# A change to a kernel

A Trainium2 kernel in Tile for eight cores. Each change is traced through the code before it is run; then its result is given, and at the end why.

## The inputs

From the reference program:

~~~python
kernel_name = 'mk_cond_resid_d2_seqx_r2_6c9119'
~~~

The reference program's inputs, by name, type and shape, before any split over the cores:

~~~text
x: bfloat16 [8, 1024, 512]
cond_1024: bfloat16 [8, 512]
L0_cond_base_up: bfloat16 [512, 512]
L0_cond_base_down: bfloat16 [512, 512]
L0_cond_ln_gamma: bfloat16 [512]
L0_cond_ln_beta: bfloat16 [512]
L0_cond_W1: bfloat16 [512, 512]
L0_cond_bias1: bfloat16 [512]
L0_cond_W2: bfloat16 [512, 16384]
L0_cond_bias2: bfloat16 [16384]
L1_cond_Wx: bfloat16 [512, 2048]
L1_cond_Wh: bfloat16 [512, 2048]
L1_cond_b: bfloat16 [2048]
~~~

## The kernel

This version passes the check below.

~~~python
import concourse.bass as bass
from concourse import mybir
from concourse.masks import make_identity
from concourse.kernels.custom_comms.mesh import tile_mesh_allgather_device, tile_mesh_alltoall_device
from concourse.libnrt import PhysicalAddress, get_dma_mask_from_physical, logical_to_physical_core_id
BF = mybir.dt.bfloat16
F32 = mybir.dt.float32
I32 = mybir.dt.int32
ACT = mybir.ActivationFunctionType
ALU = mybir.AluOpType
GROUPS = [list(range(8))]
T, D, NB, BL = 1024, 512, 4, 256
LAST = 3
FILL = (11, 1, 2)
PICK = 16
WINDOWS = ((0, (256, 256)), (512, (256, 256)))
CHECK = 768
LAG = 1
TOL = 2.0 ** -7
EIGHT = ("core_a", "core_b", "hbm")
def input_shard_spec():
    return {
        "x": (EIGHT, None, None),
        "L0_cond_W2": (None, EIGHT),
        "L0_cond_bias2": (EIGHT,),
    }
def kernel(tc, ins, outs):
    nc = tc.nc
    out = outs[0]
    pe, act, dve, pool = nc.tensor, nc.scalar, nc.vector, nc.gpsimd
    pid = nc.scalar.partition_id()
    def after(later, earlier):
        tc.add_manual_dep(later.ins, earlier.ins.name,
                          mybir.DependencyInfo(mybir.DependencyClass.Sync, mybir.DependencyReason.DATA),
                          reason="load order")
    with (
        tc.sbuf_pool(name="keep", bufs=1) as keep,
        tc.psum_pool(name="pz", bufs=3) as pz,
        tc.psum_pool(name="pm", bufs=2) as pm,
    ):
        ident = keep.tile([128, 128], BF, name="ident")
        make_identity(nc, ident[:])
        consts = keep.tile([128, 32], F32, name="consts")
        Wx = keep.tile([128, 4, 2048], BF, name="Wx")
        Wh = keep.tile([128, 4, 2048], BF, name="Wh")
        x1T = keep.tile([128, 4, T], BF, name="x1T")
        xz = keep.tile([128, 4, 4, T], BF, name="xz")
        H = [keep.tile([128, 4, T + 1], BF, name=f"H{i}") for i in range(2)]
        cend = keep.tile([128, 4], F32, name="cend")
        dmax = keep.tile([128, 4 * NB], F32, name="dmax")
        bad = keep.tile([128, 4 + 4 * NB], BF, name="bad")
        cfull = keep.tile([128, 4, 2 * BL + 1], F32, name="cfull")
        ramp = keep.tile([128, 2 * BL], F32, name="ramp")
        pool.memset(dmax[:], 0.0)
        pool.memset(bad[:], 0.0)
        pool.memset(cfull[:, :, 0], 0.0)
        pool.iota(ramp[:], pattern=[[1, 2 * BL]], base=1, channel_multiplier=0, allow_small_or_imprecise_dtypes=True)
        ones = keep.tile([128, 128], BF, name="ones")
        pool.memset(ones[:], 1.0)
        with tc.sbuf_pool(name="early", bufs=1) as early:
            x = early.tile([128, 8, D], BF, name="x")
            xv = ins["x"][0, :, :].rearrange("(a p) d -> p a d", p=128)
            bd = early.tile([128, 4, D], BF, name="bd")
            W1 = early.tile([128, 4, D], BF, name="W1")
            W2 = early.tile([128, 2, 4, 1024], BF, name="W2")
            bu = early.tile([128, 4, D], BF, name="bu")
            w2v = ins["L0_cond_W2"][:, :].rearrange("(k p) (b n) -> p b k n", p=128, b=2)
            cond = early.tile([8, D], BF, name="cond")
            rows = [early.tile([n, 128], BF, name=f"rows{n}") for n in (8, 4, 20)]
            bias2 = early.tile([128, 2, 8], BF, name="bias2")
            nc.sync.dma_start(out=cond[:], in_=ins["cond_1024"][:, :])
            for t, i, n, name in ((0, 0, 4, "L0_cond_ln_gamma"), (0, 4, 4, "L0_cond_ln_beta"), (1, 0, 4, "L0_cond_bias1"),
                                  (2, 0, 16, "L1_cond_b")):
                nc.scalar.dma_start(out=rows[t][i:i + n, :], in_=ins[name][:].rearrange("(a p) -> a p", p=128))
            nc.scalar.dma_start(out=bias2[:], in_=ins["L0_cond_bias2"][:].rearrange("(b p r) -> p b r", b=2, p=128))
            nc.scalar.dma_start(
                out=rows[2][16:20, :],
                in_=ins["cond_1024"][bass.ds(pid, 1), :].rearrange("o (a p) -> (o a) p", p=128),
            )
            nc.sync.dma_start(out=x[:, 0:4, :], in_=xv[:, 0:4, :])
            nc.sync.dma_start(out=bd[:], in_=ins["L0_cond_base_down"][:, :].rearrange("(k p) n -> p k n", p=128))
            nc.sync.dma_start(out=W1[:], in_=ins["L0_cond_W1"][:, :].rearrange("(k p) n -> p k n", p=128))
            for i in range(4):
                if i == 3:
                    nc.sync.dma_start(out=x[:, 4:8, :], in_=xv[:, 4:8, :])
                b, kk = i // 2, i % 2
                nc.sync.dma_start(out=W2[:, b, 2 * kk:2 * kk + 2, :], in_=w2v[:, b, 2 * kk:2 * kk + 2, :])
            nc.sync.dma_start(out=bu[:], in_=ins["L0_cond_base_up"][:, :].rearrange("(k p) n -> p k n", p=128))
            warm = early.tile([128, 1], F32, name="warm")
            blank = early.tile([128, 512], BF, name="blank")
            rstd = early.tile([8, 1], F32, name="rstd")
            pool.memset(rstd[:], -0.5)
            with tc.manual_schedule(engines={mybir.EngineType.PE, mybir.EngineType.DVE, mybir.EngineType.Activation}):
                dve.memset(blank[:], 0.0)
                dve.memset(warm[:], 0.0)
                act.activation(out=warm[:], in_=warm[:], func=ACT.Gelu)
                pb = pz.tile([128, 512], F32, name="pblank", tag="z")
                def fill(n, dst=None):
                    for _ in range(n):
                        pe.matmul(pb[:] if dst is None else dst, lhsT=blank[:, :128], rhs=blank[:], start=True, stop=True)
                fill(FILL[0])
                st = early.tile([8, 6], F32, name="st")
                mv = early.tile([8, 2], F32, name="mv")
                veps = early.tile([8, 1], F32, name="veps")
                cn = early.tile([8, D], BF, name="cn")
                dve.bn_stats(out=st[:], in_=cond[:])
                dve.bn_aggr(out=mv[:], in_=st[:])
                dve.tensor_scalar(out=veps[:], in0=mv[:, 1:2], scalar1=1e-5, scalar2=None, op0=ALU.add)
                pool.tensor_tensor(out=rstd[:], in0=veps[:], in1=rstd[:], op=ALU.pow)
                dve.tensor_scalar(out=cn[:], in0=cond[:], scalar1=mv[:, 0:1], scalar2=rstd[:], op0=ALU.subtract, op1=ALU.mult)
                pc = pm.tile([128, 64], BF, name="pc", tag="pm")
                pcn = pc[:, 32:64].rearrange("p (k s) -> p k s", k=4)
                for k in range(4):
                    pe.transpose(pcn[:, k, :], cn[:, k * 128:(k + 1) * 128], ident[:8, :8])
                xT = early.tile([128, 4, T], BF, name="xT")
                midT = early.tile([128, 4, T], BF, name="midT")
                half = [slice(0, 512), slice(512, T)]
                def flip_x(h, k, pt):
                    for a in range(4):
                        pe.transpose(pt[:, a * 128:(a + 1) * 128], x[:, 4 * h + a, k * 128:(k + 1) * 128], ident[:])
                def keep_x(h, k, pt):
                    if k == 3 or (k == 1 and h):
                        act.copy(out=xT[:, k, half[h]], in_=pt[:])
                    else:
                        dve.tensor_copy(out=xT[:, k, half[h]], in_=pt[:])
                for kk in range(2):
                    pt = pz.tile([128, 2, 1024], BF, name="ptx", tag="z")
                    for k in range(2):
                        flip_x(0, 2 * kk + k, pt[:, k, 0:512])
                    for k in range(2):
                        keep_x(0, 2 * kk + k, pt[:, k, 0:512])
                pmid, pairs = {}, {}
                def pair(m, h):
                    z = pz.tile([128, 2, 512], F32, name="zd", tag="z")
                    pairs[m, h] = z
                    return z[:, 0, :], z[:, 1, :]
                def down(dst, m, h):
                    for k in range(4):
                        pe.matmul(dst, lhsT=bd[:, k, m * 128:(m + 1) * 128], rhs=xT[:, k, half[h]], start=k == 0, stop=False)
                    pmid[m, h] = dst
                def up(m, h):
                    pe.matmul(pmid[m, h], lhsT=fac[:, 3, m * 128:(m + 1) * 128], rhs=u[:, half[h]], start=False, stop=True)
                def mid(m, h):
                    up(m, h)
                    up(m + 1, h)
                    act.activation(out=midT[:, m:m + 2, half[h]], in_=pairs[m, h][:], func=ACT.Gelu)
                a0, a1 = pair(0, 0)
                down(a0, 0, 0)
                pe.transpose(pc[:, 20:28], rows[0][:], ident[:8, :8])
                pe.transpose(pc[:, 16:20], rows[1][:], ident[:4, :4])
                dve.tensor_copy(out=consts[:, 16:28], in_=pc[:, 16:28])
                down(a1, 1, 0)
                cs = early.tile([128, 4, 8], F32, name="cs")
                cT = early.tile([128, 4, 8], BF, name="cT")
                wide = lambda c0: consts[:, c0:c0 + 4].unsqueeze(2).to_broadcast([128, 4, 8])
                dve.tensor_tensor(out=cs[:], in0=pcn, in1=wide(20), op=ALU.mult)
                dve.tensor_tensor(out=cT[:], in0=cs[:], in1=wide(24), op=ALU.add)
                ph = pm.tile([128, 4, 8], F32, name="ph", tag="pm")
                for m in range(4):
                    for k in range(4):
                        pe.matmul(ph[:, m, :], lhsT=W1[:, k, m * 128:(m + 1) * 128], rhs=cT[:, k, :], start=k == 0, stop=k == 3)
                hs = early.tile([128, 4, 8], F32, name="hs")
                hT = early.tile([128, 4, 8], BF, name="hT")
                dve.tensor_tensor(out=hs[:], in0=ph[:], in1=wide(16), op=ALU.add)
                act.activation(out=hT[:], in_=hs[:], func=ACT.Gelu)
                w2s = early.tile([128, 2, 8, 8], F32, name="w2s")
                pw = pm.tile([128, 2, 2, 8, 8], F32, name="pw", tag="pm")
                def second(b, kk):
                    for r in range(8):
                        for k in range(2):
                            pe.matmul(pw[:, b, kk, r, :], lhsT=W2[:, b, 2 * kk + k, r:r + 1017:8], rhs=hT[:, 2 * kk + k, :],
                                      start=k == 0, stop=k == 1)
                c0, c1 = pair(2, 0)
                down(c0, 2, 0)
                second(0, 0)
                pr = c1.bitcast(BF)[:, 0:20]
                pe.transpose(pr, rows[2][:], ident[:20, :20])
                dve.tensor_copy(out=consts[:, 0:16], in_=pr[:, 0:16])
                for i in range(2):
                    dve.tensor_copy(out=H[i][:, :, 0], in_=pr[:, 16:20])
                e0, e1 = pair(0, 1)
                fill(FILL[1], e0)
                second(0, 1)
                down(c1, 3, 0)
                fill(FILL[2], e0)
                second(1, 0)
                early_x = [z.bitcast(BF)[:, 0:512] for z in (e0, e1)]
                for k in range(2):
                    flip_x(1, k, early_x[k])
                for k in range(2):
                    keep_x(1, k, early_x[k])
                pt = pm.tile([128, 512], BF, name="pt", tag="pm")
                flip_x(1, 2, pt[:])
                keep_x(1, 2, pt[:])
                second(1, 1)
                pt = pm.tile([128, 512], BF, name="pt", tag="pm")
                flip_x(1, 3, pt[:])
                keep_x(1, 3, pt[:])
                dve.tensor_tensor(out=w2s[:], in0=pw[:, :, 0], in1=bias2[:].unsqueeze(3).to_broadcast([128, 2, 8, 8]), op=ALU.add)
                wsend = early.tile([128, 8, 16], BF, name="wsend")
                wready = dve.tensor_tensor(out=wsend[:].rearrange("p s (b r) -> p b r s", b=2), in0=pw[:, :, 1], in1=w2s[:], op=ALU.add)
                wrecv = early.tile([128, 8, 16], BF, name="wrecv")
                tile_mesh_alltoall_device(tc, wrecv[:], wsend[:], "R p S f -> S p R f", replica_groups=GROUPS)
                for dst, name in ((Wx, "L1_cond_Wx"), (Wh, "L1_cond_Wh")):
                    wv = ins[name][:, :].rearrange("(k p) n -> p k n", p=128)
                    for k in range(4):
                        ld = nc.sync.dma_start(out=dst[:, k, :], in_=wv[:, k, :])
                        after(ld, wready)
                low = lambda kind, db: wrecv[:, kind * 2 + db // 2, (db % 2) * 8:(db % 2) * 8 + 8]
                fac = early.tile([8, 4, D], BF, name="fac")
                u = early.tile([8, T], BF, name="u")
                def flip(kind, dst):
                    for db in range(4):
                        pe.transpose(dst[:, db * 128:(db + 1) * 128], low(kind, db), ident[:])
                def project(h, copy):
                    pu = pm.tile([128, 512], F32, name="puu", tag="pm")
                    for k in range(4):
                        pe.matmul(pu[:8, :], lhsT=low(2, k), rhs=xT[:, k, half[h]], start=k == 0, stop=k == 3)
                    copy(out=u[:, half[h]], in_=pu[:8, :])
                Wu = early.tile([128, 4, D], BF, name="Wu")
                def fold(k):
                    pu = pm.tile([128, D], F32, name="pu", tag="pm")
                    pe.matmul(pu[:], lhsT=fac[:, 1, k * 128:(k + 1) * 128], rhs=fac[:, 0, :], start=True, stop=False)
                    for q in range(4):
                        pe.matmul(pu[:, q * 128:(q + 1) * 128], lhsT=bu[:, q, k * 128:(k + 1) * 128], rhs=ident[:], start=False, stop=q == 3)
                    dve.tensor_copy(out=Wu[:, k, :], in_=pu[:])
                down(e0, 0, 1)
                pf = pm.tile([8, 2, D], BF, name="pf", tag="pm")
                flip(3, pf[:, 0, :])
                flip(0, pf[:, 1, :])
                dve.tensor_copy(out=fac[:, 3, :], in_=pf[:, 0, :])
                act.copy(out=fac[:, 0, :], in_=pf[:, 1, :])
                project(0, dve.tensor_copy)
                down(e1, 1, 1)
                pf = pm.tile([8, 2, D], BF, name="pf", tag="pm")
                flip(1, pf[:, 0, :])
                act.copy(out=fac[:, 1, :], in_=pf[:, 0, :])
                project(1, dve.tensor_copy)
                mid(0, 0)
                fold(0)
                mid(2, 0)
                fold(1)
                mid(0, 1)
                d0, d1 = pair(2, 1)
                down(d0, 2, 1)
                fold(2)
                down(d1, 3, 1)
                fold(3)
                mid(2, 1)
                act.activation(out=warm[:], in_=warm[:], func=ACT.Sigmoid)
                for h in range(2):
                    for m in range(4):
                        pt = pm.tile([128, 512], F32, name="pout", tag="pm")
                        for k in range(4):
                            pe.matmul(pt[:], lhsT=Wu[:, k, m * 128:(m + 1) * 128], rhs=midT[:, k, half[h]], start=k == 0, stop=k == 3)
                        dve.scalar_tensor_tensor(out=x1T[:, m, half[h]], in0=xT[:, m, half[h]], scalar=2.0, in1=pt[:],
                                                 op0=ALU.mult, op1=ALU.add)
        with tc.sbuf_pool(name="work", bufs=3) as work:
            cprev = {}
            moved = work.tile([128, 4, 2 * BL], BF, name="moved", bufs=1)
            recv = work.tile([128, NB, 8, 1024], BF, name="recv", bufs=1)
            def gates(zi, zf, zo, zg, n, eng=pool):
                sf = work.tile([128, BL], F32, name="sf")[:, :n]
                act.activation(out=sf, in_=zf, func=ACT.Sigmoid)
                si = work.tile([128, BL], BF, name="si")[:, :n]
                act.activation(out=si, in_=zi, func=ACT.Sigmoid)
                tg = work.tile([128, BL], BF, name="tg")[:, :n]
                act.activation(out=tg, in_=zg, func=ACT.Tanh)
                ig = work.tile([128, BL], BF, name="ig")[:, :n]
                eng.tensor_tensor(out=ig, in0=si, in1=tg, op=ALU.mult)
                so = work.tile([128, BL], BF, name="so")[:, :n]
                act.activation(out=so, in_=zo, func=ACT.Sigmoid)
                return sf, ig, so
            def window(t0):
                return max((ws, ws + sum(sizes)) for ws, sizes in WINDOWS if ws <= t0)
            def state(u, sf, ig, so):
                m, t0, n, p, sm = u
                ws, we = window(t0)
                l0 = t0 - ws
                t = slice(t0 + 1, t0 + n + 1)
                if p == LAST:
                    c = cfull[:, m, l0 + 1:l0 + n + 1]
                    if t0 and l0 == 0:
                        dve.tensor_copy(out=cfull[:, m, 0:1], in_=cend[:, m:m + 1])
                else:
                    c = work.tile([128, BL], F32, name="c", bufs=6)[:, :n]
                init = cfull[:, m, l0:l0 + 1] if p > LAST and t0 == CHECK else 0.0 if t0 == 0 else cend[:, m:m + 1] if l0 == 0 else cprev[m]
                dve.tensor_tensor_scan(out=c, data0=sf, data1=ig, initial=init, op0=ALU.mult, op1=ALU.add)
                cprev[m] = c[:, n - 1:n]
                if p == LAST and t0 + n == we < T:
                    dve.tensor_copy(out=cend[:, m:m + 1], in_=c[:, n - 1:n])
                tch = work.tile([128, BL], BF, name="tch")[:, :n]
                act.activation(out=tch, in_=c, func=ACT.Tanh)
                src = H[(p + 1) % 2][:, m, t]
                dst = H[p % 2][:, m, t] if p <= LAST else work.tile([128, BL], BF, name="hn")[:, :n]
                eng = dve if p >= LAST and t0 >= CHECK else pool
                eng.tensor_tensor(out=dst, in0=so, in1=tch, op=ALU.mult)
                if p >= LAST:
                    if sm is not None:
                        dve.tensor_tensor(out=sm[:, m, :], in0=dst, in1=x1T[:, m, t0:t0 + n], op=ALU.add)
                    if p == LAST and t0 >= CHECK:
                        return
                    df = work.tile([128, BL], BF, name="df")[:, :n]
                    dve.tensor_tensor(out=df, in0=dst, in1=src, op=ALU.subtract)
                    if p == LAST:
                        act.activation(out=df, in_=df, func=ACT.Square)
                        dve.tensor_scalar(out=moved[:, m, l0:l0 + n], in0=df, scalar1=TOL * TOL, scalar2=None, op0=ALU.is_gt)
                    else:
                        j = m * NB + l0 // 128 % 2
                        dve.tensor_reduce(out=dmax[:, j:j + 1], in_=df, axis=mybir.AxisListType.X, op=ALU.max, apply_absolute_value=True)
                        dve.tensor_scalar(out=bad[:, 4 + j:5 + j], in0=dmax[:, j:j + 1], scalar1=TOL, scalar2=None, op0=ALU.is_gt)
            def verify(ws, n, slot):
                key = work.tile([128, 2 * BL], F32, name="key", bufs=1)[:, :n - 1]
                top = work.tile([128, PICK], F32, name="top", bufs=1)
                idx = work.tile([128, PICK], I32, name="idx", bufs=1)
                xg = work.tile([128, 4, 4, PICK], F32, name="xg", bufs=1)
                cg = work.tile([128, 4, PICK, 2], F32, name="cg", bufs=1)
                hg = work.tile([128, 4, PICK, 2], BF, name="hg", bufs=1)
                def pick():
                    cnt = pm.tile([128, 2 * BL], F32, name="cnt", tag="pm")
                    for k in range(4):
                        pe.matmul(cnt[:, :n], lhsT=ones[:], rhs=moved[:, k, :n], start=k == 0, stop=k == 3)
                    dve.scalar_tensor_tensor(out=key, in0=cnt[:, :n - 1], scalar=0.5, in1=ramp[:, :n - 1],
                                             op0=ALU.is_gt, op1=ALU.mult)
                    for r in range(0, PICK, 8):
                        dve.max(out=top[:, r:r + 8], in_=key)
                        dve.match_replace(out=key, in_to_replace=top[:, r:r + 8], in_values=key, imm_value=0.0)
                    dve.tensor_scalar(out=idx[:], in0=top[:], scalar1=1.0, scalar2=0.0, op0=ALU.subtract, op1=ALU.max)
                def fetch(i0, k):
                    _, at = nc.values_load_multi_w_load_instructions(
                        idx[0:1, i0:i0 + k], engines=[mybir.EngineType.Pool], min_val=0, max_val=n - 2,
                        skip_runtime_bounds_check_because="entries of ramp less one, clamped at 0 just above")
                    for i, r in enumerate(at, i0):
                        pool.tensor_copy(out=xg[:, :, :, i:i + 1], in_=xz[:, :, :, bass.ds(r + (ws + 1), 1)])
                        pool.tensor_copy(out=cg[:, :, i, :], in_=cfull[:, :, bass.ds(r + 1, 2)])
                        pool.tensor_copy(out=hg[:, :, i, :], in_=H[LAST % 2][:, :, bass.ds(r + (ws + 1), 2)])
                def judge():
                    z = pm.tile([128, 4, 4, PICK], F32, name="zv", tag="pm")
                    for m in range(4):
                        for g in range(4):
                            for k in range(4):
                                pe.matmul(z[:, m, g, :], lhsT=Wh[:, k, g * D + m * 128:g * D + m * 128 + 128],
                                          rhs=hg[:, k, :, 0], start=k == 0, stop=k == 3)
                    V = lambda name, d: work.tile([128, 4, PICK], d, name=name, bufs=1)
                    zs = work.tile([128, 4, 4, PICK], F32, name="zvs", bufs=1)
                    zsum = dve.tensor_tensor(out=zs[:], in0=z[:], in1=xg[:], op=ALU.add)
                    f, i, g, o = V("vf", F32), V("vi", BF), V("vg", BF), V("vo", BF)
                    act.activation(out=f[:], in_=zs[:, :, 1, :], func=ACT.Sigmoid)
                    act.activation(out=i[:], in_=zs[:, :, 0, :], func=ACT.Sigmoid)
                    act.activation(out=g[:], in_=zs[:, :, 3, :], func=ACT.Tanh)
                    act.activation(out=o[:], in_=zs[:, :, 2, :], func=ACT.Sigmoid)
                    c, e, h, w = V("vc", F32), V("ve", F32), V("vh", BF), V("vw", F32)
                    dve.tensor_tensor(out=c[:], in0=f[:], in1=cg[:, :, :, 0], op=ALU.mult)
                    dve.tensor_tensor(out=i[:], in0=i[:], in1=g[:], op=ALU.mult)
                    dve.tensor_tensor(out=c[:], in0=c[:], in1=i[:], op=ALU.add)
                    act.activation(out=g[:], in_=c[:], func=ACT.Tanh)
                    dve.tensor_tensor(out=e[:], in0=c[:], in1=cg[:, :, :, 1], op=ALU.subtract)
                    dve.tensor_tensor(out=e[:], in0=e[:], in1=e[:], op=ALU.mult)
                    wide = dve.tensor_tensor(out=w[:], in0=cg[:, :, :, 1], in1=cg[:, :, :, 1], op=ALU.mult)
                    after(wide, zsum)
                    dve.tensor_scalar(out=w[:], in0=w[:], scalar1=1.0, scalar2=4 * TOL * TOL, op0=ALU.max, op1=ALU.mult)
                    dve.tensor_tensor(out=w[:], in0=e[:], in1=w[:], op=ALU.is_gt)
                    dve.tensor_tensor(out=h[:], in0=o[:], in1=g[:], op=ALU.mult)
                    dve.tensor_tensor(out=h[:], in0=h[:], in1=hg[:, :, :, 1], op=ALU.subtract)
                    dve.tensor_tensor(out=h[:], in0=h[:], in1=h[:], op=ALU.mult)
                    dve.tensor_scalar(out=h[:], in0=h[:], scalar1=TOL * TOL, scalar2=None, op0=ALU.is_gt)
                    dve.tensor_tensor(out=w[:], in0=w[:], in1=h[:], op=ALU.max)
                    dve.tensor_reduce(out=bad[:, slot:slot + 1], in_=w[:].rearrange("p a b -> p (a b)"),
                                      axis=mybir.AxisListType.X, op=ALU.max)
                    left = work.tile([128, 1], F32, name="left", bufs=1)
                    dve.tensor_reduce(out=left[:], in_=key, axis=mybir.AxisListType.X, op=ALU.max)
                    dve.tensor_scalar(out=bad[:, slot + 1:slot + 2], in0=left[:], scalar1=0.5, scalar2=None, op0=ALU.is_gt)
                return pick, fetch, judge
            def xunit(m, t0, n):
                z = pz.tile([128, 4, BL], F32, name="z")
                cs = slice(t0, t0 + n)
                for g in range(4):
                    for k in range(4):
                        pe.matmul(z[:, g, :n], lhsT=Wx[:, k, g * D + m * 128:g * D + m * 128 + 128], rhs=x1T[:, k, cs],
                                  start=k == 0, stop=k == 3)
                dve.tensor_tensor(out=xz[:, m, :, cs], in0=z[:, :, :n],
                                  in1=consts[:, m:m + 13:4].unsqueeze(2).to_broadcast([128, 4, n]), op=ALU.add)
                return gates(*(xz[:, m, g, cs] for g in range(4)), n)
            def fine(m, t0, n, p):
                z = pz.tile([128, 4, BL], F32, name="z")
                src = H[(p + 1) % 2]
                cs = slice(t0, t0 + n)
                own = 4 if p < LAST else 0 if t0 >= CHECK else 3
                for g in range(4):
                    if g >= own:
                        pe.matmul(z[:, g, :n], lhsT=ident[:], rhs=xz[:, m, g, cs], start=True, stop=False)
                    for k in range(4):
                        pe.matmul(z[:, g, :n], lhsT=Wh[:, k, g * D + m * 128:g * D + m * 128 + 128], rhs=src[:, k, cs],
                                  start=k == 0 and g < own, stop=k == 3)
                if own:
                    zs = work.tile([128, 4, BL], F32, name="zs", bufs=2)[:, :own, :n]
                    dve.tensor_tensor(out=zs, in0=z[:, :own, :n], in1=xz[:, m, :own, cs], op=ALU.add)
                return gates(*(zs[:, g, :] if g < own else z[:, g, :n] for g in range(4)), n, pool if own else dve)
            def unit(u):
                m, t0, n, p, sm = u
                if p == 0:
                    return xunit(m, t0, n)
                return fine(m, t0, n, p)
            def transpose_out(parts, dst, copy=act.copy):
                po = pm.tile([128, D], F32, name="po", tag="pm")
                for k in range(4):
                    for i, part in enumerate(parts):
                        pe.matmul(po[:, k * 128:(k + 1) * 128], lhsT=part(k), rhs=ident[:], start=i == 0,
                                  stop=i == len(parts) - 1)
                copy(out=dst, in_=po[:])
            def outblock(cc, t0, n, sm):
                q = len(sent)
                sent.append(t0)
                nb = n // 128
                j, o = t0 // BL, t0 % BL * 4
                mine = slice(o, o + nb * D)
                for b in range(nb):
                    ts = slice(b, b + n - nb + 1, nb)
                    xs = slice(t0 + b, t0 + b + n - nb + 1, nb)
                    hs = slice(t0 + b + 1, t0 + b + n - nb + 2, nb)
                    if sm is not None:
                        parts = [lambda k: sm[:, k, ts]]
                    else:
                        parts = [lambda k: x1T[:, k, xs], lambda k: H[LAST % 2][:, k, hs]]
                    transpose_out(parts, recv[:, j, 0, o + b * D:o + (b + 1) * D],
                                  dve.tensor_copy if t0 >= 2 * BL else act.copy)
                for arm in tc.SwitchCoreId([mybir.EngineType.Pool, mybir.EngineType.SP]):
                    rank = arm.logical % 8
                    root = arm.logical - rank
                    phys = lambda lg: logical_to_physical_core_id(lg, arm.node_id_4, trn_type="TRN2")
                    if rank:
                        to = PhysicalAddress.from_phys(phys(root))
                        cc.remote_dma(recv[:, j, rank, mine], recv[:, j, 0, mine], remote_sem=cc.sems[q], pid=to.pnc,
                                      routing_id=to.rid,
                                      dma_engine_mask=get_dma_mask_from_physical(arm.pa.phys, phys(root)))
                    else:
                        if q == 0:
                            cc.wait_entry_barrier(synchronizes=[recv[:, :, 1:, :]])
                        k = sum(bin(get_dma_mask_from_physical(phys(root + r), arm.pa.phys)).count("1") for r in range(1, 8))
                        cc.wait_inc(cc.sems[q], k, acquire=[recv[:, j, 1:, mine]])
                        nc.sync.dma_start(
                            out=out[:, t0:t0 + n, :].rearrange("r (p b) d -> p r (b d)", b=nb),
                            in_=recv[:, j, :, mine],
                        )
            def order():
                for ws, sizes in WINDOWS:
                    for p in range(LAST + 1):
                        t0 = ws
                        for n in sizes:
                            for q in range(2 if p == LAST and t0 >= CHECK else 1):
                                w = 128 if p == LAST and t0 >= CHECK else n
                                sm = None
                                if p == LAST and t0 + w < T:
                                    sm = work.tile([128, 4, w], BF, name=f"sm{w}", bufs=2)
                                for m in range(4):
                                    yield (m, t0, w, p, sm)
                                t0 += w
                for t0 in range(CHECK, T, 128):
                    for m in range(4):
                        yield (m, t0, 128, LAST + 1, None)
            sent = []
            pend, todo = [], []
            def finish_unit(cc):
                u, args = pend.pop(0)
                state(u, *args)
                m, t0, n, p, sm = u
                end = t0 + n
                if p == LAST and m == 3:
                    todo.append([4 if end <= 2 * BL else 5, lambda: outblock(cc, t0, n, sm)])
                    ws, we = window(t0)
                    if end == we < T:
                        pool.tensor_copy(out=H[1 - LAST % 2][:, :, end], in_=H[LAST % 2][:, :, end])
                    if end == we < T or end == CHECK:
                        pick, fetch, judge = verify(ws, end - ws, 0 if ws == 0 else 2)
                        first = 6
                        todo.append([first, pick])
                        step = 1 if ws == 0 else 4
                        for i in range(0, PICK, step):
                            todo.append([first + 3 + i // step, lambda i=i: fetch(i, step)])
                        todo.append([first + (20 if ws == 0 else 9), judge])
            def advance(cc):
                for it in todo:
                    it[0] -= 1
                for it in [it for it in todo if it[0] <= 0]:
                    todo.remove(it)
                    it[1]()
            with tc.collective(replica_groups=GROUPS, shared_outs=[recv[:]], sems=NB + 1, stream="gather") as cc:
                with tc.manual_schedule(engines={mybir.EngineType.PE}):
                    for u in order():
                        pend.append((u, unit(u)))
                        if len(pend) > LAG:
                            finish_unit(cc)
                        advance(cc)
                    while pend:
                        finish_unit(cc)
                    while todo:
                        advance(cc)
            lflag = keep.tile([128, 1], F32, name="lflag")
            def local_flag(lflag_all=True):
                if lflag_all:
                    dve.tensor_scalar(out=bad[:, 4:], in0=dmax[:], scalar1=TOL, scalar2=None, op0=ALU.is_gt)
                pb = pm.tile([128, 4 + 4 * NB], F32, name="pb", tag="pm")
                pe.matmul(pb[:], lhsT=ones[:], rhs=bad[:], start=True, stop=True)
                dve.tensor_reduce(out=lflag[:], in_=pb[:], axis=mybir.AxisListType.X, op=ALU.max)
            local_flag(False)
            gflags = keep.tile([128, 8, 1], F32, name="gflags")
            tile_mesh_allgather_device(tc, gflags[:], lflag[:], "R p f -> S p R f", replica_groups=GROUPS)
            gany = keep.tile([128, 1], F32, name="gany")
            dve.tensor_reduce(out=gany[:], in_=gflags[:].rearrange("p r f -> p (r f)"), axis=mybir.AxisListType.X, op=ALU.max)
            gint = keep.tile([128, 1], I32, name="gint")
            dve.tensor_copy(out=gint[:], in_=gany[:])
            go = nc.values_load(gint[0:1, 0:1], min_val=0, max_val=128)
            with tc.If(go > 0):
                lint = keep.tile([128, 1], I32, name="lint")
                dve.memset(bad[:], 0.0)
                dve.tensor_copy(out=lint[:], in_=lflag[:])
                hf = H[LAST % 2]
                def repair():
                    dve.memset(cend[:], 0.0)
                    with tc.For_i(0, NB) as j, tc.For_i(0, 4) as m:
                        cs = bass.ds(j * BL, BL)
                        t = bass.ds(j * BL + 1, BL)
                        ms = bass.ds(m, 1)
                        z = pz.tile([128, 4, BL], F32, name="z")
                        for g in range(4):
                            for k in range(4):
                                pe.matmul(z[:, g, :], lhsT=Wh[:, k, bass.ds(m * 128 + g * D, 128)],
                                          rhs=hf[:, k, cs], start=k == 0, stop=k == 3)
                        zs = work.tile([128, 4, BL], F32, name="zs", bufs=2)
                        dve.tensor_tensor(out=zs[:], in0=z[:], in1=xz[:, ms, :, cs].rearrange("p o g t -> p (o g) t"), op=ALU.add)
                        sf, ig, so = gates(*(zs[:, g, :] for g in range(4)), BL)
                        c = work.tile([128, BL], F32, name="c", bufs=6)
                        dve.tensor_tensor_scan(out=c[:], data0=sf, data1=ig, initial=cend[:, ms], op0=ALU.mult, op1=ALU.add)
                        dve.tensor_copy(out=cend[:, ms], in_=c[:, BL - 1:BL])
                        tch = work.tile([128, BL], BF, name="tch")
                        act.activation(out=tch[:], in_=c[:], func=ACT.Tanh)
                        hn = work.tile([128, BL], BF, name="hn")
                        pool.tensor_tensor(out=hn[:], in0=so, in1=tch[:], op=ALU.mult)
                        hold = hf[:, ms, t].rearrange("p o t -> p (o t)")
                        df = work.tile([128, BL], BF, name="df")
                        dve.tensor_tensor(out=df[:], in0=hn[:], in1=hold, op=ALU.subtract)
                        dve.tensor_reduce(out=dmax[:, bass.ds(m * NB + j, 1)], in_=df[:],
                                          axis=mybir.AxisListType.X, op=ALU.max, apply_absolute_value=True)
                        dve.tensor_copy(out=hold, in_=hn[:])
                    local_flag()
                    dve.tensor_copy(out=lint[:], in_=lflag[:])
                with tc.For_i(0, 32):
                    more = nc.values_load(lint[0:1, 0:1], min_val=0, max_val=128)
                    with tc.If(more > 0):
                        with tc.For_i(0, 16):
                            again = nc.values_load(lint[0:1, 0:1], min_val=0, max_val=128)
                            with tc.If(again > 0):
                                with tc.For_i(0, 2):
                                    repair()
                for j in range(NB):
                    o = work.tile([128, 4, BL], BF, name="sm256", bufs=2)[:].rearrange("p a b -> p (a b)").rearrange("p (c d) -> p c d", c=2)
                    for b in range(2):
                        xs = slice(j * BL + b, j * BL + b + BL - 1, 2)
                        hs = slice(j * BL + b + 1, j * BL + b + BL, 2)
                        transpose_out([lambda k: x1T[:, k, xs], lambda k: H[LAST % 2][:, k, hs]], o[:, b, :])
                    got = nc.dram_tensor(f"got{j}", [8, 128, 1024], BF)
                    tile_mesh_allgather_device(tc, got[:, :, :], o.rearrange("p b d -> p (b d)"), "R p f -> S R p f",
                                               replica_groups=GROUPS)
                    nc.sync.dma_start(
                        out=out[:, j * BL:(j + 1) * BL, :].rearrange("r (p b) d -> r p (b d)", b=2), in_=got[:, :, :]
                    )
~~~

## The check

Each version is built for the chip and then run in the instruction-level simulator with its race detector on. The run must end, and the outputs must be finite and agree with the reference within bounds. A version can fail by a data race, a semaphore race, a deadlock, NaN or inf, wrong values, a read of memory that it has not written, or a refusal by the build. The simulator fills memory that was never written with NaN and refuses most reads of bytes that still belong to an earlier tile. Tile gives a tile its slot at its first write; tiles of one tag take their slots in the order in which the code first writes them, while other ready work may be reordered; a deadlock over slots is found when the kernel is built. The race detector takes semaphore waits and drains, with what follows from them, as order. Queue order serves between TensorE's matmuls and transposes, except in the row-tile case below; on another engine it does not order a compute instruction's write after an earlier compute instruction's read, whatever the distance. It also counts as data races, when nothing orders them, two engines on one PSUM bank and 32-partition quadrant, reads included; two matmuls from different row tiles of one tiling mode into one bank and quadrant; and two Pool instructions in which different Q7 cores both read or both write the same 16 partitions, the cores being counted from each operand's start partition. A wait on an engine's compute instruction covers its earlier compute instructions. Most reads of SBUF or PSUM bytes last written under another tensor's name are refused, padding included.

## Change 1, to the kernel above

~~~diff
--- before.py
+++ after.py
@@ -48,7 +48,7 @@
         H = [keep.tile([128, 4, T + 1], BF, name=f"H{i}") for i in range(2)]
         cend = keep.tile([128, 4], F32, name="cend")
         dmax = keep.tile([128, 4 * NB], F32, name="dmax")
-        bad = keep.tile([128, 4 + 4 * NB], BF, name="bad")
+        bad = keep.tile([128, 3 + 4 * NB], BF, name="bad")
         cfull = keep.tile([128, 4, 2 * BL + 1], F32, name="cfull")
         ramp = keep.tile([128, 2 * BL], F32, name="ramp")
         pool.memset(dmax[:], 0.0)
@@ -308,14 +308,15 @@
                     else:
                         j = m * NB + l0 // 128 % 2
                         dve.tensor_reduce(out=dmax[:, j:j + 1], in_=df, axis=mybir.AxisListType.X, op=ALU.max, apply_absolute_value=True)
-                        dve.tensor_scalar(out=bad[:, 4 + j:5 + j], in0=dmax[:, j:j + 1], scalar1=TOL, scalar2=None, op0=ALU.is_gt)
+                        dve.tensor_scalar(out=bad[:, 3 + j:4 + j], in0=dmax[:, j:j + 1], scalar1=TOL, scalar2=None, op0=ALU.is_gt)
+            ALL = 2 * PICK
+            xg = work.tile([128, 4, 4, ALL], F32, name="xg", bufs=1)
+            cg = work.tile([128, 4, ALL, 2], F32, name="cg", bufs=1)
+            hg = work.tile([128, 4, ALL, 2], BF, name="hg", bufs=1)
             def verify(ws, n, slot):
                 key = work.tile([128, 2 * BL], F32, name="key", bufs=1)[:, :n - 1]
                 top = work.tile([128, PICK], F32, name="top", bufs=1)
                 idx = work.tile([128, PICK], I32, name="idx", bufs=1)
-                xg = work.tile([128, 4, 4, PICK], F32, name="xg", bufs=1)
-                cg = work.tile([128, 4, PICK, 2], F32, name="cg", bufs=1)
-                hg = work.tile([128, 4, PICK, 2], BF, name="hg", bufs=1)
                 def pick():
                     cnt = pm.tile([128, 2 * BL], F32, name="cnt", tag="pm")
                     for k in range(4):
@@ -325,52 +326,52 @@
                     for r in range(0, PICK, 8):
                         dve.max(out=top[:, r:r + 8], in_=key)
                         dve.match_replace(out=key, in_to_replace=top[:, r:r + 8], in_values=key, imm_value=0.0)
+                    left = work.tile([128, 1], F32, name="left", bufs=1)
+                    dve.tensor_reduce(out=left[:], in_=key, axis=mybir.AxisListType.X, op=ALU.max)
+                    dve.tensor_scalar(out=bad[:, slot:slot + 1], in0=left[:], scalar1=0.5, scalar2=None, op0=ALU.is_gt)
                     dve.tensor_scalar(out=idx[:], in0=top[:], scalar1=1.0, scalar2=0.0, op0=ALU.subtract, op1=ALU.max)
                 def fetch(i0, k):
                     _, at = nc.values_load_multi_w_load_instructions(
                         idx[0:1, i0:i0 + k], engines=[mybir.EngineType.Pool], min_val=0, max_val=n - 2,
                         skip_runtime_bounds_check_because="entries of ramp less one, clamped at 0 just above")
-                    for i, r in enumerate(at, i0):
+                    for i, r in enumerate(at, i0 + slot * PICK):
                         pool.tensor_copy(out=xg[:, :, :, i:i + 1], in_=xz[:, :, :, bass.ds(r + (ws + 1), 1)])
                         pool.tensor_copy(out=cg[:, :, i, :], in_=cfull[:, :, bass.ds(r + 1, 2)])
                         pool.tensor_copy(out=hg[:, :, i, :], in_=H[LAST % 2][:, :, bass.ds(r + (ws + 1), 2)])
-                def judge():
-                    z = pm.tile([128, 4, 4, PICK], F32, name="zv", tag="pm")
-                    for m in range(4):
-                        for g in range(4):
-                            for k in range(4):
-                                pe.matmul(z[:, m, g, :], lhsT=Wh[:, k, g * D + m * 128:g * D + m * 128 + 128],
-                                          rhs=hg[:, k, :, 0], start=k == 0, stop=k == 3)
-                    V = lambda name, d: work.tile([128, 4, PICK], d, name=name, bufs=1)
-                    zs = work.tile([128, 4, 4, PICK], F32, name="zvs", bufs=1)
-                    zsum = dve.tensor_tensor(out=zs[:], in0=z[:], in1=xg[:], op=ALU.add)
-                    f, i, g, o = V("vf", F32), V("vi", BF), V("vg", BF), V("vo", BF)
-                    act.activation(out=f[:], in_=zs[:, :, 1, :], func=ACT.Sigmoid)
-                    act.activation(out=i[:], in_=zs[:, :, 0, :], func=ACT.Sigmoid)
-                    act.activation(out=g[:], in_=zs[:, :, 3, :], func=ACT.Tanh)
-                    act.activation(out=o[:], in_=zs[:, :, 2, :], func=ACT.Sigmoid)
-                    c, e, h, w = V("vc", F32), V("ve", F32), V("vh", BF), V("vw", F32)
-                    dve.tensor_tensor(out=c[:], in0=f[:], in1=cg[:, :, :, 0], op=ALU.mult)
-                    dve.tensor_tensor(out=i[:], in0=i[:], in1=g[:], op=ALU.mult)
-                    dve.tensor_tensor(out=c[:], in0=c[:], in1=i[:], op=ALU.add)
-                    act.activation(out=g[:], in_=c[:], func=ACT.Tanh)
-                    dve.tensor_tensor(out=e[:], in0=c[:], in1=cg[:, :, :, 1], op=ALU.subtract)
-                    dve.tensor_tensor(out=e[:], in0=e[:], in1=e[:], op=ALU.mult)
-                    wide = dve.tensor_tensor(out=w[:], in0=cg[:, :, :, 1], in1=cg[:, :, :, 1], op=ALU.mult)
-                    after(wide, zsum)
-                    dve.tensor_scalar(out=w[:], in0=w[:], scalar1=1.0, scalar2=4 * TOL * TOL, op0=ALU.max, op1=ALU.mult)
-                    dve.tensor_tensor(out=w[:], in0=e[:], in1=w[:], op=ALU.is_gt)
-                    dve.tensor_tensor(out=h[:], in0=o[:], in1=g[:], op=ALU.mult)
-                    dve.tensor_tensor(out=h[:], in0=h[:], in1=hg[:, :, :, 1], op=ALU.subtract)
-                    dve.tensor_tensor(out=h[:], in0=h[:], in1=h[:], op=ALU.mult)
-                    dve.tensor_scalar(out=h[:], in0=h[:], scalar1=TOL * TOL, scalar2=None, op0=ALU.is_gt)
-                    dve.tensor_tensor(out=w[:], in0=w[:], in1=h[:], op=ALU.max)
-                    dve.tensor_reduce(out=bad[:, slot:slot + 1], in_=w[:].rearrange("p a b -> p (a b)"),
-                                      axis=mybir.AxisListType.X, op=ALU.max)
-                    left = work.tile([128, 1], F32, name="left", bufs=1)
-                    dve.tensor_reduce(out=left[:], in_=key, axis=mybir.AxisListType.X, op=ALU.max)
-                    dve.tensor_scalar(out=bad[:, slot + 1:slot + 2], in0=left[:], scalar1=0.5, scalar2=None, op0=ALU.is_gt)
-                return pick, fetch, judge
+                return pick, fetch
+            def judge():
+                z = pm.tile([128, 4, 4, ALL], F32, name="zv", tag="pm")
+                for m in range(4):
+                    for g in range(4):
+                        for k in range(4):
+                            pe.matmul(z[:, m, g, :], lhsT=Wh[:, k, g * D + m * 128:g * D + m * 128 + 128],
+                                      rhs=hg[:, k, :, 0], start=k == 0, stop=k == 3)
+                V = lambda name, d: work.tile([128, 4, ALL], d, name=name, bufs=1)
+                zs = work.tile([128, 4, 4, ALL], F32, name="zvs", bufs=1)
+                zsum = dve.tensor_tensor(out=zs[:], in0=z[:], in1=xg[:], op=ALU.add)
+                f, i, g, o = V("vf", F32), V("vi", BF), V("vg", BF), V("vo", BF)
+                act.activation(out=f[:], in_=zs[:, :, 1, :], func=ACT.Sigmoid)
+                act.activation(out=i[:], in_=zs[:, :, 0, :], func=ACT.Sigmoid)
+                act.activation(out=g[:], in_=zs[:, :, 3, :], func=ACT.Tanh)
+                act.activation(out=o[:], in_=zs[:, :, 2, :], func=ACT.Sigmoid)
+                c, e, h, w = V("vc", F32), V("ve", F32), V("vh", BF), V("vw", F32)
+                dve.tensor_tensor(out=c[:], in0=f[:], in1=cg[:, :, :, 0], op=ALU.mult)
+                dve.tensor_tensor(out=i[:], in0=i[:], in1=g[:], op=ALU.mult)
+                dve.tensor_tensor(out=c[:], in0=c[:], in1=i[:], op=ALU.add)
+                act.activation(out=g[:], in_=c[:], func=ACT.Tanh)
+                dve.tensor_tensor(out=e[:], in0=c[:], in1=cg[:, :, :, 1], op=ALU.subtract)
+                dve.tensor_tensor(out=e[:], in0=e[:], in1=e[:], op=ALU.mult)
+                wide = dve.tensor_tensor(out=w[:], in0=cg[:, :, :, 1], in1=cg[:, :, :, 1], op=ALU.mult)
+                after(wide, zsum)
+                dve.tensor_scalar(out=w[:], in0=w[:], scalar1=1.0, scalar2=4 * TOL * TOL, op0=ALU.max, op1=ALU.mult)
+                dve.tensor_tensor(out=w[:], in0=e[:], in1=w[:], op=ALU.is_gt)
+                dve.tensor_tensor(out=h[:], in0=o[:], in1=g[:], op=ALU.mult)
+                dve.tensor_tensor(out=h[:], in0=h[:], in1=hg[:, :, :, 1], op=ALU.subtract)
+                dve.tensor_tensor(out=h[:], in0=h[:], in1=h[:], op=ALU.mult)
+                dve.tensor_scalar(out=h[:], in0=h[:], scalar1=TOL * TOL, scalar2=None, op0=ALU.is_gt)
+                dve.tensor_tensor(out=w[:], in0=w[:], in1=h[:], op=ALU.max)
+                dve.tensor_reduce(out=bad[:, 2:3], in_=w[:].rearrange("p a b -> p (a b)"),
+                                  axis=mybir.AxisListType.X, op=ALU.max)
             def xunit(m, t0, n):
                 z = pz.tile([128, 4, BL], F32, name="z")
                 cs = slice(t0, t0 + n)
@@ -471,13 +472,14 @@
                     if end == we < T:
                         pool.tensor_copy(out=H[1 - LAST % 2][:, :, end], in_=H[LAST % 2][:, :, end])
                     if end == we < T or end == CHECK:
-                        pick, fetch, judge = verify(ws, end - ws, 0 if ws == 0 else 2)
+                        pick, fetch = verify(ws, end - ws, 0 if ws == 0 else 1)
                         first = 6
                         todo.append([first, pick])
                         step = 1 if ws == 0 else 4
                         for i in range(0, PICK, step):
                             todo.append([first + 3 + i // step, lambda i=i: fetch(i, step)])
-                        todo.append([first + (20 if ws == 0 else 9), judge])
+                        if ws:
+                            todo.append([first + 9, judge])
             def advance(cc):
                 for it in todo:
                     it[0] -= 1
@@ -498,8 +500,8 @@
             lflag = keep.tile([128, 1], F32, name="lflag")
             def local_flag(lflag_all=True):
                 if lflag_all:
-                    dve.tensor_scalar(out=bad[:, 4:], in0=dmax[:], scalar1=TOL, scalar2=None, op0=ALU.is_gt)
-                pb = pm.tile([128, 4 + 4 * NB], F32, name="pb", tag="pm")
+                    dve.tensor_scalar(out=bad[:, 3:], in0=dmax[:], scalar1=TOL, scalar2=None, op0=ALU.is_gt)
+                pb = pm.tile([128, 3 + 4 * NB], F32, name="pb", tag="pm")
                 pe.matmul(pb[:], lhsT=ones[:], rhs=bad[:], start=True, stop=True)
                 dve.tensor_reduce(out=lflag[:], in_=pb[:], axis=mybir.AxisListType.X, op=ALU.max)
             local_flag(False)
~~~

### Trace

1. The diff, in order.
 - `bad` shrinks from 20 to 19 BF columns.
 - The per-block flag goes from `bad[:, 4 + j:5 + j]` to `bad[:, 3 + j:4 + j]`.
 - `xg`, `cg`, `hg` leave `verify` and become single tiles with `ALL = 32` columns.
 - `pick` gains `left` and its flag into `bad[:, slot:slot+1]`.
 - `fetch` writes at `i0 + slot * PICK`.
 - One `judge` covers 32 picks: PSUM tile `zv` (tag `pm`), `zvs`, and eight `V` tiles at 32 columns, with its result in `bad[:, 2:3]`.
 - `finish_unit` passes slot 0 or 1 and queues `judge` only when `ws` is nonzero.
 - `local_flag` uses `bad[:, 3:]` and a 19-column `pb`.

2. Columns of `bad`. With NB = 4 the width is 3 + 16 = 19. `j = m * NB + l0 // 128 % 2` peaks at 12 + 1 = 13, so the last block flag is column 16. `left` flags take columns 0 and 1, and the judge takes 2. `bad[:, 3:]` is 16 wide, as is `dmax`. `pool.memset(bad[:], 0.0)` writes every column before `pe.matmul(pb[:], lhsT=ones[:], rhs=bad[:]...)`. No column is shared or unwritten.

3. PSUM size of the new `zv`. Its bytes per partition are 4*4*32*4 = 2048, exactly one bank. `pz` holds three slots of `[128, 4, 256]` F32, 4096 bytes or two banks each, which makes 6; `pm` adds 2 of one bank. All 8 banks are used, as before. Each `z[:, m, g, :]` group of four k matmuls closes before the next begins. The Trainium skill's PSUM page says `first_mm` clears bits over the bank, not data, so finished groups keep their sums.

4. Are all 32 columns written before `judge`? For window 0 the fetch arguments are i0 = 0..15, giving columns 0..15. For the second call slot is 1, and i0 = 0, 4, 8, 12 with k = 4 give 16..19, 20..23, 24..27, 28..31. The first call's fetches come due at counts 9 to 24 after its last unit U. The window at 512 has 24 units before its first LAST unit, and CHECK is met at the fourth LAST unit, about U+28. The second fetches have counts 9 to 12 and the judge 15. Every column is therefore written in code order before `rhs=hg[:, k, :, 0]` reads it.

5. Does a later pass overwrite what window 0's fetches read? `cfull` is rewritten by the state of unit U+25, which runs on trip U+26. The last window-0 fetch is issued on trip U+24, counting the decrement on trip U+1. `H[1]` reads reach r + 2 = 512 at r = 510, while the second window writes from 513. Tracked dependencies order the Pool reads against the DVE scan. Runtime indices remain bounded by `max_val=n - 2`: 510 and 254.

6. `left` in `pick`: it reads `key` after both `match_replace` calls, which is the same final `key` the old judge read. `left` is a one-slot tag with two tiles; the first one's last reader is the `is_gt` line just below, so the second can take the slot. `top` and `key` likewise end with the first call's `pick`, and `idx` with its fetches, before the second `pick` writes them in code order. The `after(wide, zsum)` edge stays, now issued once.

7. SBUF space. The widened tiles roughly double, and the total has to be formed. `keep`, per partition, rounded to 32 bytes: ident 256, consts 128, Wx 16384, Wh 16384, x1T 8192, xz 32768, two H of 8200 rounded to 8224 = 16448, cend 32, dmax 64, bad 64, cfull 8208 rounded to 8224, ramp 2048, ones 256, and lflag, gflags, gany, gint, lint 5*32 = 160. The sum is 101408.

8. `work`, opened after `early` has closed, default bufs 3: moved 4096, recv 4*8*1024*2 = 65536, sf 3*1024 = 3072, si/tg/ig/so 4*3*512 = 6144, c 6*1024 = 6144, tch, hn and df 3*1536 = 4608, zs 2*4096 = 8192, key 2048, top 64, idx 64, sm256 2*2048 = 4096, sm128 2*1024 = 2048, left 32. The sum is 106144.

9. The pick tiles. Before: xg 1024, cg 512, hg 256, zvs 1024, four F32 `V` tiles of 256 = 1024, four BF of 128 = 512, together 4352. After the change each doubles: 2048 + 1024 + 512 + 2048 + 2048 + 1024 = 8704.

10. Totals. The old kernel takes 101408 + 106144 + 4352 = 211904 bytes. The new takes 101408 + 106144 + 8704 = 216256. The Trainium skill's SBUF page gives 224 KiB active less a 16 KiB descriptor scratch, about 208 KiB = 212992 bytes. The passing version leaves 1088 bytes, consistent with that limit; the new one exceeds it by 3264.

11. Could slots be shared so that the sum shrinks? All of these are distinct tags in one open pool, and `keep` stays open around it. `bufs=1` on every widened tile already is the minimum. `hn`, `tch`, `df` and `sf` take the pool's `bufs=3`, so their three slots are real; the repair loop's `hn` sets the 512-byte size. `early` plays no part: it ends before `work` opens. Unrounded sizes save well under 200 bytes, less than the 3264 needed. The helpers' own buffers are not printed and could only add.

12. Weighing. Indices, bank size, write-before-read order and slot reuse all close. The space sum does not: 216256 bytes against about 212992, on every schedule and at build time. The residual doubt is the exact usable size, which the page gives as approximate. The expected first failure is a build refusal for lack of SBUF.

Verdict before the run: the build refuses it (chance of passing: 17 in 100).

### Result

The version was refused by the build.

~~~text
ValueError: Not enough space for pool "work" with 112.15625 kb per partition, max_allocated=0 in MemoryType.SB. There was 108.8125 kb per partition left
Pool allocated at kernel.py:301
~~~

## Trying a fix

Steps 9 and 10 of the trace found this fault. Pool "work" asks 112.15625 kb per partition, the 114848 bytes of 106144 plus 8704, against 108.8125 kb, 111424 bytes, left. A repair must free 3424 bytes while keeping the single 32-column judge.

~~~diff
--- before.py
+++ after.py
@@ -348,12 +348,14 @@
                                       rhs=hg[:, k, :, 0], start=k == 0, stop=k == 3)
                 V = lambda name, d: work.tile([128, 4, ALL], d, name=name, bufs=1)
-                zs = work.tile([128, 4, 4, ALL], F32, name="zvs", bufs=1)
+                zs = xg
                 zsum = dve.tensor_tensor(out=zs[:], in0=z[:], in1=xg[:], op=ALU.add)
-                f, i, g, o = V("vf", F32), V("vi", BF), V("vg", BF), V("vo", BF)
+                quad = work.tile([128, 4, 4, ALL], F32, name="key", bufs=1)
+                f, c, e, w = (quad[:, q] for q in range(4))
+                i, g, o = V("vi", BF), V("vg", BF), V("vo", BF)
                 act.activation(out=f[:], in_=zs[:, :, 1, :], func=ACT.Sigmoid)
                 act.activation(out=i[:], in_=zs[:, :, 0, :], func=ACT.Sigmoid)
                 act.activation(out=g[:], in_=zs[:, :, 3, :], func=ACT.Tanh)
                 act.activation(out=o[:], in_=zs[:, :, 2, :], func=ACT.Sigmoid)
-                c, e, h, w = V("vc", F32), V("ve", F32), V("vh", BF), V("vw", F32)
+                h = V("vh", BF)
                 dve.tensor_tensor(out=c[:], in0=f[:], in1=cg[:, :, :, 0], op=ALU.mult)
                 dve.tensor_tensor(out=i[:], in0=i[:], in1=g[:], op=ALU.mult)
~~~

Summing in place in xg frees 2048 bytes. Placing the four F32 judge tiles in the 2048-byte key slot frees another 2048, so work needs 110752 bytes and 672 remain. Both key tiles have their last reader in pick, before judge; xg is read only by the sum. The new risk is a first write to a quarter of quad out of code order, or a fault the space refusal hid. Both seem small. Chance of passing: 86 in 100.

The patched version passed the check.

The run confirms that the request for `work` now fits and that nothing behind the refusal fails; the patched version was not run on a chip. The patch cures the fault and keeps the single 32-column `judge`. It gives up separate storage for the sum and the F32 temporaries. Which of its two savings would do alone is arithmetic: neither, at 2048 bytes each. "xg is read only by the sum" is false: through `zs = xg`, the four activations read it too.

## Why change 1 failed

The rule is borne out by the message's figure for `work`: without `offset=`, all tags of a pool must fit at once, here beside `keep`, which stays open around it. Before the change the 16-column width protected these lines: `work` took 110496 bytes, which fitted with 928 to spare. The repair is a cure because the space is no longer requested: the sum reuses `xg`, and the F32 temporaries reuse the slot of `key`.

On a chip. The build refuses this version, so no program exists and nothing reaches a chip.

The trace in hindsight. The verdict was right. Steps 7 to 10 decided it: the sum for `work` in steps 8 and 9 equals the message's figure to the byte. Step 10 is false at "exceeds it by 3264", a figure that step 11 repeats: the excess is 3424. It is also false at "leaves 1088 bytes": the old kernel had 928 spare. The 160 bytes between come from the limit or from allocations not printed; which, the message does not tell. Step 11's "Unrounded sizes save well under 200 bytes" is false: H 48, `cfull` 16, `bad` 26, `cend` 16, four small `keep` tiles 112 and `left` 28 make 246, still too little. Step 11 is also wrong that "the repair loop's `hn` sets the 512-byte size": the `hn` in `state` is allocated as `[128, BL]` too, before it is sliced. Step 11 asked whether slots could be shared and looked only at the tags as written; the patched version fits because `judge` shares the slot of `key`, whose last reader is in `pick`, and also sums in place in `xg`. As to the doubt in step 12, the message settles what was left for `work`, not the exact usable size.

To carry over. When a change widens tiles in a kernel that nearly fills SBUF, add up every tag of the pool in bytes, with padding, beside the pool that stays open around it. Here a growth of 4352 bytes met a margin of 928.
